# A change to a kernel

A Trainium2 kernel in raw Bass. Each change is traced through the code before it is run; then its result is given, and at the end why.

## The inputs

From the reference program:

~~~python
kernel_name = 'mk_conv_preact_d2_conv_nchw256_r4_df77d2'
~~~

The reference program's inputs, by name, type and shape:

~~~text
x: float32 [8, 64, 16, 16]
L0_conv_in_proj_w: float32 [324, 64]
L0_conv_conv_w: float32 [128, 4]
L0_conv_conv_b: float32 [128]
L0_conv_dt_bias: float32 [4]
L0_conv_A_log: float32 [4]
L0_conv_D: float32 [4]
L0_conv_norm_w: float32 [64]
L0_conv_out_proj_w: float32 [64, 128]
L0_conv_se_w1: float32 [16, 64]
L0_conv_se_b1: float32 [16]
L0_conv_se_w2: float32 [64, 16]
L0_conv_se_b2: float32 [64]
L1_conv_bn1_g: float32 [64]
L1_conv_bn1_b: float32 [64]
L1_conv_bn1_m: float32 [64]
L1_conv_bn1_v: float32 [64]
L1_conv_conv1_w: float32 [64, 64, 3, 3]
L1_conv_bn2_g: float32 [64]
L1_conv_bn2_b: float32 [64]
L1_conv_bn2_m: float32 [64]
L1_conv_bn2_v: float32 [64]
L1_conv_conv2_w: float32 [64, 64, 3, 3]
L1_conv_threshold: float32 [1]
~~~

## The kernel

This version passes the check below. Parts that the changes do not touch are left out, as marked.

~~~python
from contextlib import ExitStack
import numpy as np
import concourse.bass as bass
from concourse import mybir
ALU = mybir.AluOpType
ACT = mybir.ActivationFunctionType
AX = mybir.AxisListType
F32 = mybir.dt.float32
BF16 = mybir.dt.bfloat16
P = 128
BATCH, CH, SIDE = 8, 64, 16
TOK = SIDE * SIDE
HALF_B = BATCH // 2
COLS = HALF_B * TOK
BANK = 512
HEADS, HDIM, NST, TAPS = 4, 16, 32, 4
CHUNK = 64
TILES = BATCH * TOK // P
IH = TILES * HEADS
PSIDE = SIDE + 2
W33 = 9 * CH
PARTS = 3
GRP = 16
GROUPS = IH // GRP
SELK = 2 * PARTS * GRP
# ... lines 26 to 31 left out
V_CWX, V_CBX = 0, 4
V_CWB, V_CBB = 5, 9
V_CWC, V_CBC = 10, 14
V_D, V_NW = 15, 16
V_G1, V_B1, V_M1, V_V1 = 17, 18, 19, 20
V_G2, V_B2, V_M2, V_V2 = 21, 22, 23, 24
V_SB1, V_SB2 = 25, 26
V_TH = 27
# ... lines 40 to 47 stand in the diff
B_N = 672
def build(nc, x, wa, wb, vec, cst, c1n, c1t, c2t, out):
    with ExitStack() as ctx:
        def sb(name, shape, dt=F32):
            return ctx.enter_context(nc.sbuf_tensor(name, shape, dt))
        def sem(name):
            return ctx.enter_context(nc.semaphore(name))
# ... lines 55 to 57 left out
        vc = sb("vc", [P, V_N])
        cs = sb("cs", [P, K_N])
# ... lines 60 to 62 left out
        ident = cs[:, K_ID:K_ID + P]
        pair = vc[:, V_PAIR:V_PAIR + P]
        half_ones = cs[:, K_HALF:K_HALF + P]
# ... lines 66 to 73 left out
        nbias = sb("nbias", [P, HALF_B])
        mhalf = sb("mhalf", [P, HALF_B])
        xc = sb("xc", [P, HALF_B, TOK])
# ... lines 77 to 83 stand in the diff
        dta = sb("dta", [P, IH])
        dtb = sb("dtb", [P, IH])
        dtz = sb("dtz", [P, IH])
        dtp = sb("dtp", [P, IH])
        dt = sb("dt", [P, IH])
        aexp = sb("aexp", [P, HEADS])
        dam = sb("dam", [P, P])
        rem = sb("rem", [P, IH])
        damp = sb("damp", [P, GROUPS, 2, PARTS, GRP], BF16)
# ... lines 93 to 114 stand in the diff
        g0 = sb("g0", [P, COLS])
        yp = sb("yp", [P, TILES, CH])
        y1 = sb("y1", [P, COLS])
        yg = sb("yg", [P, COLS])
        ysq = sb("ysq", [P, COLS])
        ms = sb("ms", [P, TILES])
        sd = sb("sd", [P, TILES])
        r0 = sb("r0", [P, TILES])
# ... lines 123 to 151 left out
        sc = sb("sc", [P, 64])
        bnp = sb("bnp", [P, 8])
        ps = ctx.enter_context(nc.psum_tensor("ps", [P, 8, BANK], F32))
# ... lines 155 to 170 stand in the diff
        xs_proj, b_proj, c_proj, dt_proj, z_proj, z0_proj, x0_proj = (
            sem(n) for n in ("xs_proj", "b_proj", "c_proj", "dt_proj", "z_proj", "z0_proj", "x0_proj"))
        x_tap0, x_tap1, x_two_taps, x_conv0, x_conv1, b_tap, c_tap, b_conv, c_conv, x_silu, b_silu, c_silu = (
# ... lines 174 to 188 stand in the diff
        s4_ready, f1_ready, f1_sb, f2_ready, sg_ready, x1_ready = (
            sem(n) for n in ("s4_ready", "f1_ready", "f1_sb", "f2_ready", "sg_ready", "x1_ready"))
        relu1, h1_ready, conv1, relu2, h2_ready, conv2, o_done = (
            sem(n) for n in ("relu1", "h1_ready", "conv1", "relu2", "h2_ready", "conv2", "o_done"))
        clipped, a4_ready, aw_ready, w_mm, w_dve, w_act = (sem(n) for n in ("clipped", "a4_ready", "aw_ready", "w_mm", "w_dve", "w_act"))
        std_ready, w_norm, w_int, wq_ready, bn_ready, norm_w_ready = (
            sem(n) for n in ("std_ready", "w_norm", "w_int", "wq_ready", "bn_ready", "norm_w_ready"))
        block = ctx.enter_context(nc.Block())
        tiles = [(j, b, k) for j in range(2) for b in range(2) for k in range(2)]
        def tile(j, b, k, h=0):
            return 8 * j + 4 * b + 2 * k + h
        def wide(ap, n):
            return ap.unsqueeze(2).broadcast_to([ap.shape[0], ap.shape[1], n])
# ... lines 202 to 213 left out
        def _(pe):
            mul = nc.tensor.matmul
# ... lines 216 to 230 left out
            for j in range(2):
                for b in range(2):
# ... lines 233 to 236 left out
                    for k in range(2):
                        col = HEADS * tile(j, b, k)
# ... lines 239 to 245 left out
            mul(ps[:, STAT, 0:1], pair, aw[:, 0:1], start=True, stop=True).then_inc(w_mm, 1)
            for m in range(2):
                mul(ps[:, XS[m], :], wa_sb[:, A_XS:A_XS + P], u[:, 2 * m:2 * m + 2, :], start=True, stop=True).then_inc(xs_proj, 1)
            pe.wait_ge(w_dve, 1)
            mul(ps[0:CH, STAT, 80:81], one_row, mxr[:, :], start=True, stop=True)
            mul(ps[CH:P, STAT, 80:81], one_row, mxr[:, :], start=True, stop=True).then_inc(w_mm, 1)
            for bank, col, done in ((BB, A_B, b_proj), (CB, A_C, c_proj)):
                for q in range(4):
                    j = q % 2
                    at = col + P * j + 32 * q
                    last = mul(ps[32 * q:32 * q + 32, bank, :], wa_sb[:, at:at + 32], u[:, 2 * j:2 * j + 2, :],
                               start=True, stop=True)
                last.then_inc(done, 1)
# ... lines 259 to 273 stand in the diff
                if g >= 2:
                    pe.wait_ge(scanned, g - 1)
                j, i4 = divmod(g, 4)
                o = ps[:, SPREAD[g % 2], :].rearrange("p (b h t) -> p b h t", b=2, t=CHUNK)
# ... lines 278 to 287 stand in the diff
                    for k in range(2):
                        col = P * (2 * b + k)
                        last = nc.tensor.transpose(ps[:, XTB[j], col:col + P], xc[:, 2 * j + b, P * k:P * k + P], ident)
                last.then_inc(xt_ready, 1)
            pe.wait_ge(rows_sb, 1)
            pe.wait_ge(b_tap, 4)
            spread_rows(0)
            def gate_z(m):
                mul(ps[:, Z0B[m], :], wb_sb[:, B_Z0:B_Z0 + P], u[:, 2 * m:2 * m + 2, :], start=True, stop=True).then_inc(z0_proj, 1)
            def gate_x(m):
                mul(ps[:, X0B[m], :], wb_sb[:, B_X0:B_X0 + P], u[:, 2 * m:2 * m + 2, :], start=True, stop=True).then_inc(x0_proj, 1)
            pe.wait_ge(ld_wb, 16)
            pe.wait_ge(silu_z, 1)
# ... lines 301 to 312 stand in the diff
            spread_rows(3)
            spread_rows(4)
# ... lines 315 to 405 stand in the diff
                for b in bs:
# ... lines 407 to 415 stand in the diff
                    last = mul(ps[:, SSQ[j], 2 * t:2 * t + 2], ysq[:, at], half_ones[:, 0:P:CH], start=True, stop=True)
                last.then_inc(ssq_ready, 1)
                for t in range(4):
                    at = slice(BANK * j + P * t, BANK * j + P * t + P)
                    last = mul(ps[:, OUT_T[j], P * t:P * t + P], yg[:, at], wo2[:, :], start=True, stop=True)
# ... lines 421 to 464 left out
            conv(ps[:, C2[0], :], wk2, h2, slice(0, 2)).then_inc(conv2, 1)
            pe.wait_ge(h2_ready, 3)
            for b in (2, 3):
                conv(ps[:, C2[b - 1], 0:TOK], wk2, h2, slice(b, b + 1)).then_inc(conv2, 1)
        @block.scalar
        def _(act):
            go = nc.scalar.activation
            act.dma_start(x_sb[:, 2:4, :], x[:, 2:4, :]).then_inc(ld_x1, 16)
# ... lines 473 to 483 stand in the diff
            for b in (1, 3):
                go(u[:, b, :], x_sb[:, b, :], ACT.Identity, scale=rstd[:, b:b + 1], bias=nbias[:, b:b + 1]).then_inc(u_act, 1)
            act.wait_ge(dt_neg, 1)
            go(dtb[:, :], dta[:, :], ACT.Exp).then_inc(dt_exp, 1)
            for m in range(2):
                act.wait_ge(xs_proj, m + 1)
                go(xc[:, 2 * m:2 * m + 2, :], ps[:, XS[m], :].rearrange("p (b t) -> p b t", b=2), ACT.Identity,
                   scale=vc[:, V_CWX + TAPS - 1:V_CWX + TAPS], bias=vc[:, V_CBX:V_CBX + 1])
            act.wait_ge(b_proj, 1)
            b_src = ps[:, BB, :].rearrange("p (b t) -> p b t", b=2)
            go(bc[:, :, :], b_src, ACT.Identity, scale=vc[:, V_CWB + TAPS - 1:V_CWB + TAPS], bias=vc[:, V_CBB:V_CBB + 1]).then_inc(b_tap, 1)
            go(btap[:, 0, :, :], b_src, ACT.Copy, scale=vc[:, V_CWB:V_CWB + 1]).then_inc(b_tap, 1)
            act.wait_ge(c_proj, 1)
            go(cc[:, :, :], ps[:, CB, :].rearrange("p (b t) -> p b t", b=2), ACT.Identity,
               scale=vc[:, V_CWC + TAPS - 1:V_CWC + TAPS], bias=vc[:, V_CBC:V_CBC + 1]).then_inc(c_tap, 1)
            act.wait_ge(w_dve, 2)
            go(sc[:, 25:26], sc[:, 24:25], ACT.Exp).then_inc(w_act, 1)
            act.wait_ge(zero_dam, 1)
            act.wait_ge(dt_ready, 1)
# ... lines 503 to 508 stand in the diff
                act.wait_ge(z_proj, m + 1)
                go(sz[:, BANK * m:BANK * m + BANK], ps[:, ZB[m], :], ACT.Silu).then_inc(silu_z, 1)
            for k in range(TAPS - 1):
                go(xtap1[:, k, :, :], ps[:, XS[1], :].rearrange("p (b t) -> p b t", b=2), ACT.Copy,
                   scale=vc[:, V_CWX + k:V_CWX + k + 1]).then_inc(x_tap1, 1)
                if k == 1:
                    go(xtap0[:, :, :], ps[:, XS[0], :].rearrange("p (b t) -> p b t", b=2), ACT.Copy,
                       scale=vc[:, V_CWX + 2:V_CWX + 3]).then_inc(x_tap0, 1)
# ... lines 517 to 545 stand in the diff
                if m == 1:
                    act.wait_ge(z0_proj, 2)
# ... lines 548 to 558 stand in the diff
                act.wait_ge(w_int, c + 1)
                for h in range(2):
                    s = slice(64 * h, 64 * h + 64)
                    go(wk[s, :, h, :], w[s, :].rearrange("p (a c) -> p a c", c=CH), ACT.Copy, scale=2.0, bias=-LEVELS).then_inc(wq_ready, 1)
            for j in range(2):
                act.wait_ge(yg_ready, j + 1)
                go(ysq[:, BANK * j:BANK * j + BANK], yg[:, BANK * j:BANK * j + BANK], ACT.Square).then_inc(ysq_ready, 1)
            for j in range(2):
                act.wait_ge(ms_ready, j + 1)
                go(sd[:, 8 * j:8 * j + 8], ms[:, 8 * j:8 * j + 8], ACT.Sqrt).then_inc(sd_ready, 1)
            go(preload[:, :], vc[:, V_V1:V_V1 + 1], ACT.Sigmoid)
            act.wait_ge(std_ready, 1)
            for c, (w, ld) in enumerate(((w1t, ld_w1t), (w2t, ld_w2t))):
                act.wait_ge(ld, 16)
                go(w[:, :], w[:, :], ACT.Identity, scale=sc[:, 40 + c:41 + c], bias=sc[:, 44 + c:45 + c]).then_inc(w_norm, 1)
# ... lines 574 to 583 left out
            for turn, bs in enumerate(IMAGES):
                n_b = bs.stop - bs.start
                act.wait_ge(conv1, turn + 1)
                go(qc[:, bs, :], ps[:, C1[turn], 0:TOK * n_b].rearrange("p (b t) -> p b t", b=n_b), ACT.Relu,
                   scale=bnp[:, 2:3], bias=bnp[:, 3:4]).then_inc(relu2, 1)
        @block.vector
        def _(dve):
            n = [0]
            def seal(ins):
                n[0] += 1
                ins.then_inc(dve_step, 1)
                dve.wait_ge(dve_step, n[0])
            vec_ = nc.vector
            ts, tt, stt = vec_.tensor_scalar, vec_.tensor_tensor, vec_.scalar_tensor_tensor
            def channel_stats(turn):
# ... lines 599 to 602 left out
                tt(msq[:, :], mv[:, :, 0], mv[:, :, 0], ALU.mult).then_inc(msq_ready, 1)
            def group_stats(bank, col, turn):
                g = ps[:, bank, col:col + 2 * HALF_B].rearrange("p (b e) -> p b e", e=2)
                dve.wait_ge(gm_ready, turn)
                seal(vec_.tensor_copy(gmean[:, :], g[:, :, 0]))
                seal(stt(gvar[:, :], gmean[:, :], -1.0, gmean[:, :], ALU.mult, ALU.mult))
                stt(gvar[:, :], g[:, :, 1], EPS, gvar[:, :], ALU.add, ALU.add).then_inc(var_ready, 1)
            def negative_bias(turn):
# ... lines 611 to 619 stand in the diff
                    last = vec_.bn_stats(st[:, b, :], x_sb[:, b, :])
            seal(last)
            channel_stats(1)
            dve.wait_ge(ld_w1n, 16)
            seal(vec_.tensor_reduce(aw[:, 0:1], w1n[:, :], AX.X, ALU.add, apply_absolute_value=True))
            group_stats(STAT, 0, 1)
            vec_.tensor_reduce(aw[:, 1:2], w1n[:, :], AX.X, ALU.max, apply_absolute_value=True).then_inc(aw_ready, 1)
            negative_bias(1)
            dve.wait_ge(nbias_ready, 1)
            for b in (0, 2):
                ts(u[:, b, :], x_sb[:, b, :], rstd[:, b:b + 1], nbias[:, b:b + 1], ALU.mult, ALU.add).then_inc(u_dve, 1)
# ... lines 631 to 678 left out
            def parts(step):
                for c2 in range(2):
# ... lines 681 to 689 left out
                    else:
                        ins = tt(damp[s, :, c2, 2, :], r3, damp[s, :, c2, 1, :], ALU.subtract).then_inc(parts_ready, 1)
                return ins
            dve.wait_ge(zero_dam, 1)
            dve.wait_ge(c_tap, 1)
            seal(c_earlier_tap(0))
            dve.wait_ge(da_ready, 2)
            seal(parts(0))
            dve.wait_ge(w_mm, 3)
            vec_.tensor_copy(sc[:, 12:15], ps[:, STAT, 96:99])
            seal(parts(1))
            vec_.reciprocal(sc[:, 15:16], sc[:, 12:13])
            seal(parts(2))
            ts(sc[:, 4:6], sc[:, 13:15], sc[:, 15:16], None, ALU.mult)
# ... lines 704 to 715 stand in the diff
            def products(g):
# ... lines 717 to 726 stand in the diff
            dve.wait_ge(x_tap0, 1)
            seal(x_earlier_tap(0))
            products(2)
# ... lines 730 to 732 left out
            vec_.tensor_copy(sc[:, 18:20], ps[:, STAT, 112:114]).then_inc(w_dve, 1)
# ... lines 734 to 736 left out
            xdz_v = xdz[:, :, :, :, :].rearrange("p i (r e) a d -> p i r e a d", e=2)
            def dt_x(j):
                dve.wait_ge(xt_ready, 2 - j)
                src = ps[:, XTB[j], :].rearrange("p (i r e d) -> p i r e d", r=2, e=2, d=HDIM)
                for e in range(2):
                    i8 = slice(8 * j, 8 * j + 8)
# ... lines 743 to 814 stand in the diff
                vec_.tensor_reduce(g0s[:, 2 * j:2 * j + 2], g0[:, BANK * j:BANK * j + BANK].rearrange("p (b t) -> p b t", b=2),
                                   AX.X, ALU.add).then_inc(g0_sum, 1)
            gate_sums(0)
            gated_y(1)
            def mean_square(j):
                dve.wait_ge(ssq_ready, j + 1)
                ts(ms[:, 8 * j:8 * j + 8], ps[:, SSQ[j], 0:8], 1.0 / CH, EPS, ALU.mult, ALU.add).then_inc(ms_ready, 1)
            mean_square(0)
            gate_sums(1)
            for j in range(2):
                at = slice(8 * j, 8 * j + 8)
# ... lines 826 to 901 left out
        def _(pool):
            n = [0]
            def seal(ins):
                n[0] += 1
                ins.then_inc(pool_step, 1)
                pool.wait_ge(pool_step, n[0])
            gp = nc.gpsimd
            seal(gp.memset(mhalf[:, :], -0.5))
# ... lines 910 to 922 stand in the diff
            gp.tensor_scalar(sel[:, :, :].rearrange("p e (c s) -> p (e c) s", c=2), wide(cs[0:SELK, K_SEL:K_SEL + 2 * GRP], CHUNK),
                             1.0, 0.0, ALU.mult, ALU.add).then_inc(sel_ready, 1)
            pool.wait_ge(sel_ready, 2)
            gp.tensor_scalar(delta[:, :].rearrange("p (e t) -> p e t", t=CHUNK),
# ... lines 927 to 932 stand in the diff
                d = TAPS - 1 - k
                pool.wait_ge(b_tap, k + 2)
                ins = gp.tensor_tensor(bc[:, :, d:], bc[:, :, d:], btap[:, k, :, 0:TOK - d], ALU.add)
# ... lines 936 to 951 left out
            gp.tensor_tensor(xc[:, 0:2, 1:], xc[:, 0:2, 1:], xtap0[:, :, 0:TOK - 1], ALU.add).then_inc(x_conv0, 1)
            pool.wait_ge(x_conv0, 1)
            pool.wait_ge(ld_vec, 16)
            pool.wait_ge(ld_wb, 16)
# ... lines 956 to 972 stand in the diff
                gp.tensor_tensor(g0[:, at], sg0[:, at], x0_sb[:, at], ALU.mult).then_inc(gated0, 1)
                pool.wait_ge(gated0, m + 1)
            gp.memset(h2[:, :, :, :], 0.0).then_inc(zero_conv, 1)
            pool.wait_ge(zero_conv, 1)
            pool.wait_ge(w_dve, 4)
            seal(gp.memset(sc[:, 32:34], 0.5))
            seal(gp.memset(sc[:, 34:36], -1.0))
# ... lines 980 to 1013 left out
def constants():
    c = np.zeros((P, K_N), np.float32)
    r = np.arange(P)
    c[:, K_ID:K_ID + P] = np.eye(P)
# ... lines 1018 to 1030 stand in the diff
    k, n = w.shape
    o = np.zeros((2, k, 2, n), w.dtype)
    o[0, :, 0] = w
    o[1, :, 1] = w
    return o.reshape(2 * k, 2 * n)
def kernel(x, L0_conv_in_proj_w, L0_conv_conv_w, L0_conv_conv_b, L0_conv_dt_bias, L0_conv_A_log, L0_conv_D, L0_conv_norm_w,
# ... lines 1037 to 1045 left out
    for col, w in ((A_B, wt[:, 256:288]), (A_C, wt[:, 288:320])):
        for j in range(2):
            for h in range(2):
                at = col + P * j + 64 * h + 32 * j
# ... lines 1050 to 1062 left out
    for col, s, rep in ((V_CWX, slice(0, 64), 2), (V_CWB, slice(64, 96), 4), (V_CWC, slice(96, 128), 4)):
        vec[:, col:col + TAPS] = np.tile(cw[s], (rep, 1))
        vec[:, col + TAPS] = np.tile(cb[s], rep)
    vec[:, V_D] = np.tile(np.repeat(np.asarray(L0_conv_D), HDIM), 2)
    for col, a in ((V_NW, L0_conv_norm_w), (V_G1, L1_conv_bn1_g), (V_B1, L1_conv_bn1_b), (V_M1, L1_conv_bn1_m),
                   (V_V1, L1_conv_bn1_v), (V_G2, L1_conv_bn2_g), (V_B2, L1_conv_bn2_b), (V_M2, L1_conv_bn2_m),
                   (V_V2, L1_conv_bn2_v), (V_SB2, L0_conv_se_b2)):
        vec[:, col] = np.tile(np.asarray(a), 2)
# ... lines 1071 to 1077 left out
    arrays = {
        "x_in": np.asarray(x).reshape(2, HALF_B, CH, TOK).transpose(0, 2, 1, 3).reshape(P, HALF_B, TOK),
        "wa_in": wa, "wb_in": wb, "vec_in": vec, "cst_in": constants(),
        "c1n_in": np.tile(w1.reshape(CH, W33), (2, 1)),
        "c1t_in": np.tile(w1.transpose(1, 2, 3, 0).reshape(CH, W33), (2, 1)),
        "c2t_in": np.tile(w2.transpose(1, 2, 3, 0).reshape(CH, W33), (2, 1)),
# ... lines 1084 to 1091 left out
~~~

## The check

Each version is built for the chip and then run in the instruction-level simulator with its race detector on. The run must end, and the outputs must be finite and agree with the reference within bounds. A version can fail by a data race, a semaphore race, a deadlock, NaN or inf, wrong values, a read of memory that it has not written, or a refusal by the build. The simulator fills memory that was never written with NaN and refuses most reads of bytes that still belong to an earlier tile.

## Change 1, to the kernel above

~~~diff
--- before.py
+++ after.py
@@ -40,8 +40,9 @@
 V_DTB, V_ALOG = 28, 32
 V_PAIR = 36
 V_N = 36 + P
-K_ID, K_HALF, K_ROW, K_ES, K_EM, K_DELTA, K_SEL = 0, 128, 256, 320, 448, 480, 544
-K_N = 576
+K_ID, K_HALF, K_ROW, K_DELTA, K_SEL = 0, 128, 256, 320, 384
+K_N = 416
+L_PRE, L_1, L_2, L_3, L_N = 0, 64, 128, 160, 192
 A_XS, A_B, A_C, A_DT, A_Z = 0, 128, 384, 640, 648
 A_N = 776
 B_Z0, B_X0, B_O1, B_O2, B_F1, B_F2 = 0, 128, 256, 384, 512, 544
@@ -77,7 +78,6 @@
         bc = sb("bc", [P, 2, TOK])
         cc = sb("cc", [P, 2, TOK])
         csilu = sb("csilu", [P, 2, TOK])
-        cblk = sb("cblk", [P, 2, 4, 4, CHUNK])
         btap = sb("btap", [P, TAPS - 1, 2, TOK])
         xtap1 = sb("xtap1", [P, TAPS - 1, 2, TOK])
         dtx = sb("dtx", [P, IH])
@@ -93,22 +93,22 @@
         rsel = sb("rsel", [P, CHUNK], BF16)
         sel = sb("sel", [SELK, GRP, P], BF16)
         rows3 = sb("rows3", [SELK, GROUPS, CHUNK], BF16)
-        zrow = sb("zrow", [P, CHUNK])
-        prow = sb("prow", [P, CHUNK])
-        emr = sb("emr", [P, 32])
-        pt = sb("pt", [P, IH])
+        onesq = sb("onesq", [P, P])
+        upto = sb("upto", [P, P])
+        after = sb("after", [P, P])
+        after2 = sb("after2", [P, P])
+        lx = sb("lx", [P, L_N])
+        dl1 = sb("dl1", [P, IH])
+        dl23 = sb("dl23", [P, 2, 4, 8])
         delta = sb("delta", [P, BANK])
         ell = sb("ell", [P, 2, 4, 2, HEADS, CHUNK])
-        l_end = sb("l_end", [P, TILES, HEADS])
         gsb = sb("gsb", [P, TILES, CHUNK])
-        mm = sb("mm", [P, TILES, HEADS, 2, CHUNK])
+        mm = sb("mm", [P, TILES, HEADS, CHUNK])
         bt = sb("bt", [P, 4, 4, NST])
         xdz = sb("xdz", [P, TILES, HEADS, 2, HDIM])
-        x2 = sb("x2", [P, TILES, HEADS, HDIM])
+        x2a = sb("x2a", [CH, TILES, HEADS, HDIM])
+        x2b = sb("x2b", [P, 2, 4, 2, CH])
         hc = sb("hc", [P, 3, 2, CH])
-        htmp = sb("htmp", [P, 2, CH])
-        eb = sb("eb", [P, 32])
-        hblk = sb("hblk", [P, 3, 2, 2, 2, CH])
         zbf = sb("zbf", [P, BANK], BF16)
         sz = sb("sz", [P, COLS])
         sg0 = sb("sg0", [P, COLS])
@@ -155,16 +155,16 @@
         XS, BB, CB, DTB, ZB, STAT, WARM = (0, 1), 2, 3, 4, (5, 6), 7, 6
         SPREAD, XTB = (2, 3), (0, 1)
         GB, BTB = (5, 6), 7
-        Z0B, X0B = (5, 7), (6, 4)
-        SB, YA, YI, OUT_T, SSQ, PO = (2, 3), (0, 1), (5, 6), (5, 6), (2, 3), (4, 7)
+        Z0B, X0B = (5, 7), (6, 5)
+        HB, YA, YI, OUT_T, SSQ, PO = 4, ((0, 1), (2, 3)), (5, 6), (5, 6), (0, 2), (4, 7)
         SE, C1, C2 = (0, 1), (7, 2, 3), (5, 6, 2)
         IMAGES = (slice(1, 2), slice(0, 1), slice(2, 4))
         ld_x0, ld_x1, ld_wa, ld_vec, ld_cst, ld_wb = (sem(n) for n in ("ld_x0", "ld_x1", "ld_wa", "ld_vec", "ld_cst", "ld_wb"))
         ld_w1n, ld_w1t, ld_w2t = (sem(n) for n in ("ld_w1n", "ld_w1t", "ld_w2t"))
         st_out = sem("st_out")
         dve_step, pool_step = sem("dve_step"), sem("pool_step")
-        zero_bf, zero_dam, zero_m_dve, zero_mm, zero_xdz, zero_h, zero_c, zero_conv, zero_wk = (
-            sem(n) for n in ("zero_bf", "zero_dam", "zero_m_dve", "zero_mm", "zero_xdz", "zero_h", "zero_c", "zero_conv", "zero_wk"))
+        zero_bf, zero_dam, zero_xdz, zero_conv, zero_wk, masks_ready = (
+            sem(n) for n in ("zero_bf", "zero_dam", "zero_xdz", "zero_conv", "zero_wk", "masks_ready"))
         sel_ready, delta_ready = sem("sel_ready"), sem("delta_ready")
         mv_ready, msq_ready, gm_ready, var_ready, rstd_ready, nbias_ready, u_dve, u_act = (
             sem(n) for n in ("mv_ready", "msq_ready", "gm_ready", "var_ready", "rstd_ready", "nbias_ready", "u_dve", "u_act"))
@@ -174,15 +174,15 @@
             sem(n) for n in ("x_tap0", "x_tap1", "x_two_taps", "x_conv0", "x_conv1", "b_tap", "c_tap", "b_conv", "c_conv", "x_silu", "b_silu", "c_silu"))
         a_ready, dt_arg, dt_neg, dt_exp, dt_ready, da_ready, parts_ready = (
             sem(n) for n in ("a_ready", "dt_arg", "dt_neg", "dt_exp", "dt_ready", "da_ready", "parts_ready"))
-        row_ready, rows_sb, prow_ready, emr_ready, pt_ready, pt_sb = (
-            sem(n) for n in ("row_ready", "rows_sb", "prow_ready", "emr_ready", "pt_ready", "pt_sb"))
-        spread, scanned, le_ready = sem("spread"), sem("scanned"), sem("le_ready")
+        row_ready, rows_sb, sums_ready, lx_ready, dl_ready = (
+            sem(n) for n in ("row_ready", "rows_sb", "sums_ready", "lx_ready", "dl_ready"))
+        spread, scanned = sem("spread"), sem("scanned")
         silu_z, z0_silu, gate_sb, gated0 = sem("silu_z"), sem("z0_silu"), sem("gate_sb"), sem("gated0")
-        g_ready, g_sb, m_dve, m_pool = sem("g_ready"), sem("g_sb"), sem("m_dve"), sem("m_pool")
+        g_half, g_ready, g_sb, m_ready, yi_half = (sem(n) for n in ("g_half", "g_ready", "g_sb", "m_ready", "yi_half"))
         xt_ready, bt_ready, bt_sb, xd_ready, x2_ready = (
             sem(n) for n in ("xt_ready", "bt_ready", "bt_sb", "xd_ready", "x2_ready"))
-        s_ready, h_ready, hb_dve, hb_act, yi_ready, yp_ready, ya_ready = (
-            sem(n) for n in ("s_ready", "h_ready", "hb_dve", "hb_act", "yi_ready", "yp_ready", "ya_ready"))
+        s_ready, h_ready, yi_ready, yp_ready, ya_ready = (
+            sem(n) for n in ("s_ready", "h_ready", "yi_ready", "yp_ready", "ya_ready"))
         yg_ready, ysq_ready, out_t, ssq_ready, ms_ready, sd_ready, on_ready, o_ready = (
             sem(n) for n in ("yg_ready", "ysq_ready", "out_t", "ssq_ready", "ms_ready", "sd_ready", "on_ready", "o_ready"))
         rr_ready, g0_sum, osum_ready = sem("rr_ready"), sem("g0_sum"), sem("osum_ready")
@@ -259,15 +259,24 @@
             pe.wait_ge(w_dve, 2)
             mul(ps[:, STAT, 96:99], half_ones, sc[:, 8:11], start=True, stop=True).then_inc(w_mm, 1)
             keep_warm(4)
+            pe.wait_ge(dt_arg, 1)
+            pe.wait_ge(masks_ready, 1)
+            pe.wait_ge(dt_ready, 1)
+            by_k = dtp[:, :].rearrange("p (m k e) -> p m k e", k=2, e=8)
+            sums = ps[:, DTB, CHUNK:CHUNK + L_N]
+            pairs = sums[:, L_2:L_N].rearrange("p (z m e) -> p z m e", z=2, e=8)
+            mul(sums[:, L_PRE:L_PRE + IH], upto[:, :], dtp[:, :], start=True, stop=True)
+            mul(sums[:, L_1:L_1 + IH], after[:, :], dtp[:, :], start=True, stop=True)
+            mul(pairs[:, 0], after2[:, :], by_k[:, :, 0, :], start=True, stop=True)
+            mul(pairs[:, 1], after2[:, :], by_k[:, :, 0, :], start=True, stop=False)
+            mul(pairs[:, 1], half_ones[:, 0:1].broadcast_to([P, P]), by_k[:, :, 1, :], start=False, stop=True).then_inc(sums_ready, 1)
             for m in range(2):
                 mul(ps[:, ZB[m], :], wa_sb[:, A_Z:A_Z + P], u[:, 2 * m:2 * m + 2, :], start=True, stop=True).then_inc(z_proj, 1)
-            pe.wait_ge(dt_arg, 1)
-            pe.wait_ge(da_ready, 2)
-            mul(ps[:, DTB, 256:320], dam[:, :], cs[:, K_DELTA:K_DELTA + CHUNK], start=True, stop=True)
+            pe.wait_ge(lx_ready, 1)
             pe.wait_ge(parts_ready, 2)
             pe.wait_ge(sel_ready, 2)
             for g in range(GROUPS):
-                last = mul(ps[0:SELK, DTB, CHUNK * g:CHUNK * g + CHUNK],
+                last = mul(ps[0:SELK, DTB, 256 + CHUNK * g:256 + CHUNK * g + CHUNK],
                            damp[:, g, :, :, :].rearrange("p c a e -> p (c a e)"), rsel[:, :], start=True, stop=True)
             last.then_inc(row_ready, 1)
             def spread_rows(g):
@@ -278,10 +287,17 @@
                 for head in range(HEADS):
                     last = mul(o[:, :, head, :], sel[:, HEADS * i4 + head, :], rows3[:, 2 * j:2 * j + 2, :], start=True, stop=True)
                 last.then_inc(spread, 1)
-            def inner_products(b, c):
-                k, c2 = divmod(c, 2)
-                return mul(ps[64 * c2:64 * c2 + 64, GB[b], 256 * k:256 * k + 256], bc[:, b, CHUNK * c:CHUNK * c + CHUNK],
-                           cblk[:, b, c, :, :], start=True, stop=True)
+            def inner_products(q):
+                h, j = divmod(q, 2)
+                s = slice(32 * q, 32 * q + 32)
+                for b in range(2):
+                    for c in range(4):
+                        k, c2 = divmod(c, 2)
+                        t = slice(CHUNK * c, CHUNK * c + CHUNK)
+                        col = CHUNK * (4 * b + 2 * k + h)
+                        last = mul(ps[64 * c2:64 * c2 + 64, GB[j], col:col + CHUNK], bc[s, b, t], csilu[s, b, t],
+                                   start=True, stop=True, tile_position=(32 * q, 64 * c2))
+                last.then_inc(g_half if h == 0 else g_ready, 1)
             def x_to_tokens(j):
                 pe.wait_ge(x_silu, 2 - j)
                 for b in range(2):
@@ -301,12 +317,6 @@
             gate_z(0)
             pe.wait_ge(c_conv, 1)
             spread_rows(1)
-            pe.wait_ge(prow_ready, 1)
-            for c2 in range(2):
-                mul(ps[64 * c2:64 * c2 + 64, DTB, 384:384 + IH], prow[:, :], cs[:, K_ID + IH * c2:K_ID + IH * c2 + IH],
-                    start=True, stop=True)
-            pe.wait_ge(emr_ready, 1)
-            mul(ps[:, DTB, 448:480], cs[:, K_ES:K_ES + P], emr[:, :], start=True, stop=True).then_inc(pt_ready, 1)
             spread_rows(2)
             pe.wait_ge(w_dve, 3)
             mul(ps[:, STAT, 112:114], half_ones, sc[:, 16:18], start=True, stop=True).then_inc(w_mm, 1)
@@ -315,91 +325,93 @@
             spread_rows(5)
             pe.wait_ge(silu_z, 2)
             pe.wait_ge(z0_silu, 1)
-            pe.wait_ge(c_silu, 4)
+            pe.wait_ge(c_silu, 1)
             pe.wait_ge(b_silu, 1)
-            def inner_pair(part):
-                b, c = divmod(2 * part, 4)
-                inner_products(b, c)
-                inner_products(b, c + 1).then_inc(g_ready, 1)
-            inner_pair(0)
+            for q in range(2):
+                inner_products(q)
+            for j in range(2):
+                pe.wait_ge(g_half, j + 1)
+                inner_products(2 + j)
             spread_rows(6)
-            inner_pair(1)
             spread_rows(7)
             x_to_tokens(1)
-            inner_pair(2)
-            inner_pair(3)
             pe.wait_ge(w_dve, 4)
             for b in range(2):
                 for k in range(2):
                     last = nc.tensor.transpose(ps[:, BTB, P * (2 * b + k):P * (2 * b + k) + P], bc[:, b, P * k:P * k + P], ident)
             last.then_inc(bt_ready, 1)
             x_to_tokens(0)
-            pe.wait_ge(g_sb, 4)
+            pe.wait_ge(g_sb, 2)
             gate_x(0)
             pe.wait_ge(bt_sb, 1)
-            pe.wait_ge(pt_sb, 2)
             gate_z(1)
+            gate_x(1)
+            pe.wait_ge(rows_sb, 1)
+            pe.wait_ge(x2_ready, 6)
+            for b in range(2):
+                for q in range(4):
+                    h, j = divmod(q, 2)
+                    o = ps[32 * q:32 * q + 32, HB, :].rearrange("p (c b e) -> p c b e", b=2, e=CH)[:, :, b, :]
+                    for c in (1, 2):
+                        mul(o[:, c], bt[:, 2 * b, q, :], x2b[:, c - 1, 2 * j + b, h, :], start=(b == 0 and c == 1), stop=False)
+            for b in range(2):
+                for q in range(4):
+                    h, j = divmod(q, 2)
+                    o = ps[32 * q:32 * q + 32, HB, :].rearrange("p (c b e) -> p c b e", b=2, e=CH)[:, :, b, :]
+                    for c in (0, 2):
+                        k = c // 2
+                        last = mul(o[:, c], bt[0:CH, 2 * b + k, q, :], x2a[:, tile(j, b, k, h), :, :], start=False,
+                                   stop=(b == 1 and c == 2), tile_position=(0, 32 * q))
+            last.then_inc(s_ready, 1)
+            def inside(j, b):
+                for c2 in range(2):
+                    s = slice(64 * c2, 64 * c2 + 64)
+                    for k in range(2):
+                        for e in range(2):
+                            for h in range(2):
+                                for pr in range(2):
+                                    q0 = 64 * h + 32 * pr
+                                    i, head = tile(j, b, k, h), 2 * pr + e
+                                    col = CHUNK * (2 * b + k)
+                                    mul(ps[q0:q0 + 32, YA[j][c2], col:col + CHUNK], xdz[s, i, head, :, :], mm[s, i, head, :],
+                                        start=(b, k, e) == (0, 0, 0), stop=False, tile_position=(64 * c2, q0))
+            pe.wait_ge(xd_ready, 4)
+            pe.wait_ge(m_ready, 1)
+            inside(0, 0)
+            pe.wait_ge(gate_sb, 2)
+            pe.wait_ge(h_ready, 1)
+            for h in range(2):
+                for j in range(2):
+                    q = 2 * h + j
+                    s = slice(32 * q, 32 * q + 32)
+                    if h == 1:
+                        pe.wait_ge(yi_half, j + 1)
+                    for b in range(2):
+                        for c in range(1, 4):
+                            k, c2 = divmod(c, 2)
+                            col = CHUNK * (4 * b + 2 * k + h)
+                            last = mul(ps[64 * c2:64 * c2 + 64, YI[j], col:col + CHUNK], csilu[s, b, CHUNK * c:CHUNK * c + CHUNK],
+                                       hc[s, c - 1, b, :], start=True, stop=True, tile_position=(32 * q, 64 * c2))
+                    last.then_inc(yi_half if h == 0 else yi_ready, 1)
+            pe.wait_ge(m_ready, 2)
+            inside(0, 1)
+            def from_states(j):
+                pe.wait_ge(yp_ready, 2 * j + 2)
+                for b in range(2):
+                    for c in range(1, 4):
+                        k, c2 = divmod(c, 2)
+                        s = slice(64 * c2, 64 * c2 + 64)
+                        col = CHUNK * (2 * b + k)
+                        i = tile(j, b, k)
+                        last = mul(ps[:, YA[j][c2], col:col + CHUNK], yp[s, i:i + 2, :].rearrange("p h e -> p (h e)"),
+                                   ident[s, s], start=False, stop=(b, c) in ((1, 2), (1, 3)), tile_position=(64 * c2, 0))
+                last.then_inc(ya_ready, 1)
             pe.wait_ge(scanned, 8)
-            pe.wait_ge(x2_ready, 4)
-            for c in range(3):
-                k, c2 = divmod(c, 2)
-                for b in range(2):
-                    for q in range(4):
-                        i = tile(q % 2, b, k, q // 2)
-                        col = (k * 2 + b) * CH
-                        last = mul(ps[32 * q:32 * q + 32, SB[c2], col:col + CH], bt[64 * c2:64 * c2 + 64, 2 * b + k, q, :],
-                                   x2[64 * c2:64 * c2 + 64, i, :, :], start=True, stop=True, tile_position=(64 * c2, 32 * q))
-            last.then_inc(s_ready, 1)
-            gate_x(1)
-            def inside(j, b):
-                for k in range(2):
-                    for e in range(2):
-                        for h in range(2):
-                            for pr in range(2):
-                                q0 = 64 * h + 32 * pr
-                                i, head = tile(j, b, k, h), 2 * pr + e
-                                col = P * (2 * b + k)
-                                mul(ps[q0:q0 + 32, YA[j], col:col + P], xdz[:, i, head, :, :], mm[:, i, head, :, :],
-                                    start=(b, k, e) == (0, 0, 0), stop=False)
-            pe.wait_ge(xd_ready, 4)
-            pe.wait_ge(m_dve, 1)
-            pe.wait_ge(m_pool, 1)
-            inside(0, 0)
-            pe.wait_ge(m_dve, 2)
-            pe.wait_ge(m_pool, 2)
-            inside(0, 1)
-            pe.wait_ge(gate_sb, 1)
-            pe.wait_ge(hb_dve, 2)
-            pe.wait_ge(hb_act, 2)
-            pe.wait_ge(c_silu, 5)
-            for j in range(2):
-                for b in range(2):
-                    for c in range(4):
-                        k, c2 = divmod(c, 2)
-                        col = P * (2 * b + k)
-                        o = ps[64 * c2:64 * c2 + 64, YI[j], col:col + P]
-                        if c == 0:
-                            last = mul(o, zbf[:, 0:CHUNK], zbf[:, 0:P], start=True, stop=True)
-                        else:
-                            last = mul(o, csilu[:, b, CHUNK * c:CHUNK * c + CHUNK], hblk[:, c - 1, b, j, :, :], start=True, stop=True)
-                last.then_inc(yi_ready, 1)
-            def from_states(j):
-                pe.wait_ge(yp_ready, j + 1)
-                for b in range(2):
-                    for k in range(2):
-                        col = P * (2 * b + k)
-                        i = tile(j, b, k)
-                        last = mul(ps[:, YA[j], col:col + P], yp[:, i:i + 2, :].rearrange("p h e -> p (h e)"), ident,
-                                   start=False, stop=(b, k) == (1, 1))
-                last.then_inc(ya_ready, 1)
-            pe.wait_ge(m_dve, 3)
-            pe.wait_ge(m_pool, 3)
+            pe.wait_ge(m_ready, 3)
             inside(1, 0)
             from_states(0)
-            pe.wait_ge(m_dve, 4)
-            pe.wait_ge(m_pool, 4)
+            pe.wait_ge(m_ready, 4)
             inside(1, 1)
-            pe.wait_ge(h_ready, 1)
             from_states(1)
             def gated_share(m, bs=(0, 1)):
                 pe.wait_ge(gated0, m + 1)
@@ -407,9 +419,8 @@
                     mul(ps[:, PO[m], TOK * b:TOK * b + TOK], wb_sb[:, B_O1:B_O1 + P],
                         g0[:, BANK * m + TOK * b:BANK * m + TOK * b + TOK], start=(b == 0), stop=False)
             pe.wait_ge(norm_w_ready, 1)
-            pe.wait_ge(h_ready, 1)
             for j in range(2):
-                pe.wait_ge(yp_ready, 2)
+                pe.wait_ge(yp_ready, 4)
                 pe.wait_ge(ysq_ready, j + 1)
                 for t in range(4):
                     at = slice(BANK * j + P * t, BANK * j + P * t + P)
@@ -473,11 +484,6 @@
             act.dma_start(w1n[:, :], c1n).then_inc(ld_w1n, 16)
             act.dma_start(cs[:, :], cst).then_inc(ld_cst, 16)
             act.dma_start(wb_sb[:, :], wb).then_inc(ld_wb, 16)
-            act.wait_ge(zero_bf, 1)
-            go(cblk[:, :, :, :, :].rearrange("p b c q t -> p (b c) (q t)"),
-               zbf[:, 0:4 * CHUNK].unsqueeze(1).broadcast_to([P, 8, 4 * CHUNK]), ACT.Copy).then_inc(zero_c, 1)
-            go(hblk[:, :, :, :, :, :].rearrange("p c b j h e -> p (c b) (j h e)"),
-               zbf[:, 0:4 * CH].unsqueeze(1).broadcast_to([P, 6, 4 * CH]), ACT.Copy).then_inc(zero_h, 1)
             act.wait_ge(ld_vec, 16)
             go(aexp[:, :], vc[:, V_ALOG:V_ALOG + HEADS], ACT.Exp).then_inc(a_ready, 1)
             act.wait_ge(nbias_ready, 1)
@@ -503,6 +509,8 @@
             for c2 in range(2):
                 s = slice(64 * c2, 64 * c2 + 64)
                 go(dam[s, IH * c2:IH * c2 + IH], dtp[s, :], ACT.Exp, scale=-1.0).then_inc(da_ready, 1)
+            act.wait_ge(sums_ready, 1)
+            go(lx[:, :], ps[:, DTB, CHUNK:CHUNK + L_N], ACT.Exp, scale=-1.0).then_inc(lx_ready, 1)
             for k in range(1, TAPS - 1):
                 go(btap[:, k, :, :], b_src, ACT.Copy, scale=vc[:, V_CWB + k:V_CWB + k + 1]).then_inc(b_tap, 1)
             for m in range(2):
@@ -517,29 +525,17 @@
             act.wait_ge(b_conv, 1)
             go(bc[:, :, :], bc[:, :, :], ACT.Silu).then_inc(b_silu, 1)
             act.wait_ge(c_conv, 1)
-            act.wait_ge(zero_c, 1)
-            for q in range(4):
-                s = slice(32 * q, 32 * q + 32)
-                go(cblk[s, :, :, q, :], cc[s, :, :].rearrange("p b (c t) -> p b c t", t=CHUNK), ACT.Silu).then_inc(c_silu, 1)
+            go(csilu[:, :, :], cc[:, :, :], ACT.Silu).then_inc(c_silu, 1)
             act.wait_ge(z0_proj, 1)
             go(sg0[:, 0:BANK], ps[:, Z0B[0], :], ACT.Silu).then_inc(z0_silu, 1)
             def x_silu_of(m, done):
                 act.wait_ge(done, 1)
                 go(xc[:, 2 * m:2 * m + 2, :], xc[:, 2 * m:2 * m + 2, :], ACT.Silu).then_inc(x_silu, 1)
             x_silu_of(1, x_conv1)
-            act.wait_ge(pt_ready, 1)
-            go(pt[:, :], ps[:, DTB, 384:384 + IH], ACT.Copy).then_inc(pt_sb, 1)
-            go(eb[:, :], ps[:, DTB, 448:480], ACT.Copy).then_inc(pt_sb, 1)
-            def g_out(b):
-                act.wait_ge(g_ready, 2 * b + 2)
-                o = gsb[:, :, :].rearrange("p (j b k h) t -> p b k h j t", j=2, b=2, k=2)[:, b]
-                src = ps[:, GB[b], :].rearrange("p (k h j t) -> p k h j t", k=2, h=2, j=2)
-                for k in range(2):
-                    go(o[:, k], src[:, k], ACT.Copy).then_inc(g_sb, 1)
-            g_out(0)
-            go(csilu[:, :, :], cc[:, :, :], ACT.Silu).then_inc(c_silu, 1)
+            for j in range(2):
+                act.wait_ge(g_ready, j + 1)
+                go(gsb[:, 8 * j:8 * j + 8, :].rearrange("p i t -> p (i t)"), ps[:, GB[j], :], ACT.Copy).then_inc(g_sb, 1)
             x_silu_of(0, x_conv0)
-            g_out(1)
             act.wait_ge(bt_ready, 1)
             go(bt[:, :, :, :].rearrange("p c q n -> p (c q n)"), ps[:, BTB, :], ACT.Copy).then_inc(bt_sb, 1)
             for m in range(2):
@@ -548,11 +544,8 @@
                     go(sg0[:, BANK:COLS], ps[:, Z0B[1], :], ACT.Silu)
                 act.wait_ge(x0_proj, m + 1)
                 go(x0_sb[:, BANK * m:BANK * m + BANK], ps[:, X0B[m], :], ACT.Copy).then_inc(gate_sb, 1)
-            act.wait_ge(h_ready, 1)
-            act.wait_ge(zero_h, 1)
-            for q in (2, 3):
-                s = slice(32 * q, 32 * q + 32)
-                go(hblk[s, :, :, q % 2, q // 2, :], hc[s, :, :, :], ACT.Copy).then_inc(hb_act, 1)
+            act.wait_ge(s_ready, 1)
+            go(hc[:, :, :, :].rearrange("p c b e -> p (c b e)"), ps[:, HB, 0:6 * CH], ACT.Copy).then_inc(h_ready, 1)
             go(preload[:, :], vc[:, V_V1:V_V1 + 1], ACT.Sqrt)
             def signed_weights(c, w, wk):
                 act.wait_ge(zero_wk, 2)
@@ -611,9 +604,7 @@
                 dve.wait_ge(rstd_ready, turn)
                 stt(nbias[:, :], gmean[:, :], -1.0, rstd[:, :], ALU.mult, ALU.mult).then_inc(nbias_ready, 1)
             vec_.memset(ones[:, :], 1.0)
-            seal(vec_.memset(zrow[:, :], 0.0))
             vec_.memset(zbf[:, :], 0.0).then_inc(zero_bf, 1)
-            vec_.memset(mm[0:64, 0:TILES // 2, :, 1, :], 0.0).then_inc(zero_m_dve, 1)
             for m, ld in enumerate((ld_x0, ld_x1)):
                 dve.wait_ge(ld, 16)
                 for b in (2 * m, 2 * m + 1):
@@ -704,12 +695,15 @@
             parts(3)
             seal(c_earlier_tap(1))
             tt(sc[:, 6:8], wmv[:, :, 0], sc[:, 4:6], ALU.subtract)
+            dve.wait_ge(lx_ready, 1)
+            tt(dl1[0:CH, :], dt[0:CH, :], lx[0:CH, L_1:L_1 + IH], ALU.mult)
+            dt_k0 = dt[:, :].rearrange("p (m k e) -> p m k e", k=2, e=8)[:, :, 0, :]
+            tt(dl23[:, :, :, :], dt_k0.unsqueeze(1).broadcast_to([P, 2, 4, 8]),
+               lx[:, L_2:L_N].rearrange("p (z m e) -> p z m e", z=2, e=8), ALU.mult).then_inc(dl_ready, 1)
+            dve.wait_ge(dl_ready, 1)
+            seal(tt(sc[:, 6:8], sc[:, 6:8], sc[:, 6:8], ALU.mult))
             dve.wait_ge(row_ready, 1)
-            vec_.tensor_copy(rows3[:, :, :], ps[0:SELK, DTB, 0:256].rearrange("p (g t) -> p g t", t=CHUNK)).then_inc(rows_sb, 1)
-            vec_.tensor_tensor_scan(prow[:, :], ps[:, DTB, 256:320], zrow[:, :], 1.0, ALU.mult, ALU.add).then_inc(prow_ready, 1)
-            dve.wait_ge(prow_ready, 1)
-            seal(tt(sc[:, 6:8], sc[:, 6:8], sc[:, 6:8], ALU.mult))
-            ts(emr[:, :], cs[:, K_EM:K_EM + 32], prow[:, CHUNK - 1:CHUNK], None, ALU.mult).then_inc(emr_ready, 1)
+            vec_.tensor_copy(rows3[:, :, :], ps[0:SELK, DTB, 256:512].rearrange("p (g t) -> p g t", t=CHUNK)).then_inc(rows_sb, 1)
             c_earlier_tap(2).then_inc(c_conv, 1)
             seal(tt(sc[:, 6:8], sc[:, 6:8], wmv[:, :, 1], ALU.add))
             ts(sc[:, 16:18], sc[:, 6:8], sc[:, 8:9], float(W33), ALU.mult, ALU.mult).then_inc(w_dve, 1)
@@ -717,10 +711,6 @@
                 dve.wait_ge(spread, g + 1)
                 dst = ell[:, g // 4, g % 4, :, :, :].rearrange("p b h t -> p (b h t)")
                 vec_.tensor_tensor_scan(dst, ps[:, SPREAD[g % 2], :], delta[:, :], 0.0, ALU.mult, ALU.add).then_inc(scanned, 1)
-            def chunk_decays(j):
-                dve.wait_ge(scanned, 4 * j + 4)
-                return vec_.tensor_copy(l_end[:, 8 * j:8 * j + 8, :].rearrange("p (b i) h -> p b i h", b=2),
-                                        ell[:, j, :, :, :, CHUNK - 1].rearrange("p i b h -> p b i h"))
             dve.wait_ge(delta_ready, 1)
             products(0)
             products(1)
@@ -743,72 +733,57 @@
                     tt(xdz_v[:, i8, :, e, e, :], src[:, :, :, e, :],
                        dt_v[:, i8, :, e].unsqueeze(3).broadcast_to([P, 8, 2, HDIM]), ALU.mult).then_inc(xd_ready, 1)
             products(7)
-            chunk_decays(0)
-            chunk_decays(1).then_inc(le_ready, 1)
-            l_end_v = l_end[:, :, :].rearrange("p i (r e) -> p i r e", e=2)
-            x2_v = x2[:, :, :, :].rearrange("p i (r e) d -> p i r e d", e=2)
             def x_to_end(j):
-                i8 = slice(8 * j, 8 * j + 8)
-                dve.wait_ge(xd_ready, 4 - 2 * j)
-                for e in range(2):
-                    tt(x2_v[:, i8, :, e, :], xdz_v[:, i8, :, e, e, :], l_end_v[:, i8, :, e].unsqueeze(3).broadcast_to([P, 8, 2, HDIM]),
-                       ALU.mult).then_inc(x2_ready, 1)
+                x_t = ps[:, XTB[j], :].rearrange("p (b k e d) -> p b k e d", b=2, k=2, d=HDIM)
+                tt(x2a[:, 8 * j:8 * j + 8, :, :].rearrange("p i e d -> p (i e) d"),
+                   ps[0:CH, XTB[j], :].rearrange("p (e d) -> p e d", d=HDIM),
+                   wide(dl1[0:CH, 32 * j:32 * j + 32], HDIM), ALU.mult).then_inc(x2_ready, 1)
+                for z in range(2):
+                    tt(x2b[:, z, 2 * j:2 * j + 2, :, :].rearrange("p b h (e d) -> p b (h e) d", d=HDIM), x_t[:, :, 0],
+                       dl23[:, z, 2 * j:2 * j + 2, :].unsqueeze(3).broadcast_to([P, 2, 8, HDIM]), ALU.mult).then_inc(x2_ready, 1)
             dve.wait_ge(zero_xdz, 1)
+            dve.wait_ge(dl_ready, 1)
             dt_x(1)
-            dve.wait_ge(le_ready, 1)
             x_to_end(1)
             dt_x(0)
             x_to_end(0)
             dve.wait_ge(scanned, 8)
             def blocks(j, b):
                 i4 = slice(8 * j + 4 * b, 8 * j + 4 * b + 4)
-                g = gsb[0:64, i4, :].unsqueeze(2).broadcast_to([64, 4, HEADS, CHUNK])
-                tt(mm[0:64, i4, :, 0, :], ell[0:64, j, :, b, :, :], g, ALU.mult).then_inc(m_dve, 1)
-            dve.wait_ge(zero_mm, 1)
-            dve.wait_ge(zero_m_dve, 1)
-            dve.wait_ge(g_sb, 4)
+                g = gsb[:, i4, :].unsqueeze(2).broadcast_to([P, 4, HEADS, CHUNK])
+                tt(mm[:, i4, :, :], ell[:, j, :, b, :, :], g, ALU.mult).then_inc(m_ready, 1)
+            def decayed(j):
+                dve.wait_ge(yi_ready, j + 1)
+                y_t = ps[:, YI[j], :].rearrange("p (b k e d) -> p b k e d", b=2, k=2, d=HDIM)
+                y_o = yp[:, 8 * j:8 * j + 8, :].rearrange("p (b k h) (e d) -> p b k (h e) d", b=2, k=2, d=HDIM)
+                p_t = lx[:, 32 * j:32 * j + 32].rearrange("p (b k e) -> p b k e", b=2, k=2)
+                for k in range(2):
+                    s = slice(64 * (1 - k), P)
+                    w = 64 * (1 + k)
+                    tt(y_o[s, :, k], y_t[s, :, k], p_t[s, :, k].unsqueeze(3).broadcast_to([w, 2, 8, HDIM]),
+                       ALU.mult).then_inc(yp_ready, 1)
+            dve.wait_ge(g_sb, 2)
             blocks(0, 0)
             blocks(0, 1)
-            dve.wait_ge(s_ready, 1)
-            dve.wait_ge(pt_sb, 2)
-            sa = ps[:, SB[0], 0:256].rearrange("p (k b e) -> p k b e", k=2, b=2)
-            sbk = ps[:, SB[1], 0:128].rearrange("p (b e) -> p b e", b=2)
-            ebv = eb[:, :].rearrange("p (b c h) -> p b c h", b=2, c=4)
-            def decay(dst, src, c):
-                for b in range(2):
-                    last = tt(dst[:, b, :].rearrange("p (h e) -> p h e", e=HDIM), src[:, b, :].rearrange("p (h e) -> p h e", e=HDIM),
-                              wide(ebv[:, b, c, :], HDIM), ALU.mult)
-                seal(last)
-            seal(vec_.tensor_copy(hc[:, 0, :, :], sa[:, 0, :, :]))
-            decay(htmp, hc[:, 0, :, :], 1)
-            seal(tt(hc[:, 1, :, :], htmp[:, :, :], sbk, ALU.add))
-            decay(htmp, hc[:, 1, :, :], 2)
-            tt(hc[:, 2, :, :], htmp[:, :, :], sa[:, 1, :, :], ALU.add).then_inc(h_ready, 1)
-            dve.wait_ge(h_ready, 1)
-            dve.wait_ge(zero_h, 1)
-            for q in (0, 1):
-                s = slice(32 * q, 32 * q + 32)
-                vec_.tensor_copy(hblk[s, :, :, q % 2, q // 2, :], hc[s, :, :, :]).then_inc(hb_dve, 1)
-            def decayed(j):
-                dve.wait_ge(yi_ready, j + 1)
-                tt(yp[:, 8 * j:8 * j + 8, :].rearrange("p i (h e) -> p (i h) e", e=HDIM),
-                   ps[:, YI[j], :].rearrange("p (i e) -> p i e", e=HDIM), wide(pt[:, 32 * j:32 * j + 32], HDIM),
-                   ALU.mult).then_inc(yp_ready, 1)
+            blocks(1, 0)
+            decayed(0)
+            decayed(1)
+            blocks(1, 1)
             def gated_y(j):
                 at = slice(BANK * j, BANK * j + BANK)
                 dve.wait_ge(ya_ready, j + 1)
-                seal(stt(y1[:, at], xc[:, 2 * j:2 * j + 2, :].rearrange("p b t -> p (b t)"), vc[:, V_D:V_D + 1], ps[:, YA[j], :],
-                         ALU.mult, ALU.add))
+                y_o = y1[:, at].rearrange("p (m c t) -> p m c t", c=2, t=CHUNK)
+                x_i = xc[:, 2 * j:2 * j + 2, :].rearrange("p b (k c t) -> p (b k) c t", c=2, t=CHUNK)
+                for c2 in range(2):
+                    last = stt(y_o[:, :, c2, :], x_i[:, :, c2, :], vc[:, V_D:V_D + 1],
+                               ps[:, YA[j][c2], 0:4 * CHUNK].rearrange("p (m t) -> p m t", t=CHUNK), ALU.mult, ALU.add)
+                seal(last)
                 tt(yg[:, at], y1[:, at], sz[:, at], ALU.mult).then_inc(yg_ready, 1)
             def integer_weights(c, w):
                 dve.wait_ge(w_norm, c + 1)
                 seal(ts(w[:, :], w[:, :], 1.0, -1.0, ALU.min, ALU.max))
                 seal(ts(w[:, :], w[:, :], 1.0, LEVELS / 2, ALU.add, ALU.mult))
                 ts(w[:, :], w[:, :], MAGIC, MAGIC, ALU.add, ALU.subtract).then_inc(w_int, 1)
-            blocks(1, 0)
-            decayed(0)
-            decayed(1)
-            blocks(1, 1)
             gated_y(0)
             def gate_sums(j):
                 dve.wait_ge(gated0, j + 1)
@@ -910,13 +885,10 @@
             seal(gp.memset(dam[:, :], 0.0))
             gp.memset(damp[:, :, :, :, :], 0.0).then_inc(zero_dam, 1)
             pool.wait_ge(zero_dam, 1)
-            seal(gp.memset(mm[0:64, TILES // 2:TILES, :, 1, :], 0.0))
-            seal(gp.memset(mm[64:P, 0:TILES // 2, :, 0, :], 0.0))
+            seal(gp.memset(onesq[:, :], 1.0))
             pool.wait_ge(var_ready, 1)
             gp.tensor_tensor(rstd[:, :], gvar[:, :], mhalf[:, :], ALU.pow).then_inc(rstd_ready, 1)
             pool.wait_ge(rstd_ready, 1)
-            gp.memset(mm[64:P, TILES // 2:TILES, :, 0, :], 0.0).then_inc(zero_mm, 1)
-            pool.wait_ge(zero_mm, 1)
             pool.wait_ge(ld_cst, 16)
             gp.tensor_scalar(rsel[:, :], cs[:, K_ROW:K_ROW + CHUNK], 1.0, 0.0, ALU.mult, ALU.add).then_inc(sel_ready, 1)
             pool.wait_ge(sel_ready, 1)
@@ -927,6 +899,10 @@
                              cs[:, K_DELTA:K_DELTA + CHUNK].unsqueeze(1).broadcast_to([P, 8, CHUNK]),
                              1.0, 0.0, ALU.mult, ALU.add).then_inc(delta_ready, 1)
             pool.wait_ge(delta_ready, 1)
+            gp.affine_select(upto[:, :], half_ones, [[1, P]], ALU.is_ge, 0.0, base=0, channel_multiplier=-1)
+            gp.affine_select(after[:, :], half_ones, [[-1, P]], ALU.is_gt, 0.0, base=0, channel_multiplier=1)
+            gp.affine_select(after2[:, :], onesq[:, :], [[-1, P]], ALU.is_gt, 0.0, base=0, channel_multiplier=1).then_inc(masks_ready, 1)
+            pool.wait_ge(masks_ready, 1)
             gp.memset(xdz[:, :, :, :, :], 0.0).then_inc(zero_xdz, 1)
             pool.wait_ge(zero_xdz, 1)
             for k in range(TAPS - 1):
@@ -956,17 +932,6 @@
             gp.tensor_scalar(wo2[:, :], wb_sb[:, B_O2:B_O2 + P], vc[:, V_NW:V_NW + 1], None, ALU.mult).then_inc(norm_w_ready, 1)
             pool.wait_ge(norm_w_ready, 1)
             seal(gp.memset(h1[:, :, :, :], 0.0))
-            def blocks(j, b):
-                i4 = slice(8 * j + 4 * b, 8 * j + 4 * b + 4)
-                g = gsb[64:P, i4, :].unsqueeze(2).broadcast_to([64, 4, HEADS, CHUNK])
-                gp.tensor_tensor(mm[64:P, i4, :, 1, :], ell[64:P, j, :, b, :, :], g, ALU.mult).then_inc(m_pool, 1)
-            pool.wait_ge(g_sb, 4)
-            for unit in range(4):
-                pool.wait_ge(scanned, 4 * (unit // 2) + 4)
-                if unit > 0:
-                    pool.wait_ge(m_pool, unit)
-                blocks(unit // 2, unit % 2)
-            pool.wait_ge(m_pool, 4)
             pool.wait_ge(gate_sb, 2)
             for m in range(2):
                 at = slice(BANK * m, BANK * m + BANK)
@@ -1018,13 +983,8 @@
     c[:, K_HALF:K_HALF + P] = r[:, None] // 64 == r[None] // 64
     t = np.arange(CHUNK)
     c[:, K_ROW:K_ROW + CHUNK] = (r[:, None] % 64 == t) & (t > 0)
-    rc2, rj, rb, rk, rhalf, rh = r // 64, r // 32 % 2, r // 16 % 2, r // 8 % 2, r // 4 % 2, r % 4
-    rq = 2 * rhalf + rj
-    c[:, K_ES:K_ES + P] = rq[:, None] == r[None] // 32
-    m = np.arange(32)
-    c[:, K_EM:K_EM + 32] = (rb[:, None] == m // 16) & ((2 * rk + rc2)[:, None] == m // 4 % 4) & (rh[:, None] == m % 4)
     c[:, K_DELTA:K_DELTA + CHUNK] = r[:, None] % 64 == t
-    k = np.arange(SELK)
+    k, m = np.arange(SELK), np.arange(2 * GRP)
     c[0:SELK, K_SEL:K_SEL + 2 * GRP] = (k[:, None] % GRP == m // 2) & (k[:, None] // (PARTS * GRP) == m % 2)
     return c
 def twice(w):
~~~

### Trace

1. Hunks in order.
   - Constants: `K_ES`/`K_EM` go, `K_N = 416`, `L_*` offsets appear.
   - Buffers: `cblk`, `x2`, `hblk`, `htmp`, `pt`, `eb`, `prow`, `zrow`, `emr`, `l_end` go. `onesq`, `upto`, `after`, `after2`, `lx`, `dl1`, `dl23`, `x2a`, `x2b` come; `mm` halves.
   - Banks: `X0B=(6,5)`, `HB=4`, `YA=((0,1),(2,3))`, `SSQ=(0,2)`. Semaphores follow.
   - PE: decay sums in bank 4, row-tiled inner products, direct states, K=64 inside products, row-tiled `YI`, `from_states` without chunk 0.
   - ACT: `lx` exponential, one `csilu`, `gsb` copies, `hc` copy.
   - DVE: `dl1`/`dl23`, new `x_to_end`, full-height `blocks`, new `decayed` and `gated_y`.
   - Pool: three `affine_select` masks; its `blocks` go. Host constants shrink.

2. Constants. `K_DELTA` covers 320..383, `K_SEL` 384..415, so 416 fits. `m` lost its old definition but `k, m = np.arange(SELK), np.arange(2 * GRP)` restores it with 32 values. SBUF shrinks: `mm` loses 16 KiB per partition, `cblk` 8 KiB, `hblk` 6 KiB. Space closes.

3. Masks. `upto` keeps f - p >= 0 of `half_ones`, giving inclusive prefix sums per 64-token half; `after` keeps p > f in the half; `after2` keeps p > f over 128. `half_ones` is loaded (`pool.wait_ge(ld_cst, 16)`) and `onesq` is sealed. Only the third select increments `masks_ready`. Can PE read `upto` too early? The Trainium skill says Pool cores are not held back by one another between instructions, but each core takes its instructions in order, and completion needs all eight cores. So completion of the third implies every core finished the first two. The elsewhere-seen habit of waiting after each Pool instruction makes this a point of residual doubt about the detector, not a fault by the stated rule.

4. Sums in bank 4. PE waits `dt_arg`, `masks_ready`, `dt_ready`, then writes columns 64..255. The first four groups each start; `pairs[:, 1]` starts with `stop=False` and its next matmul adds to the same columns, with no start between. The stationary `half_ones[:, 0:1].broadcast_to([P, P])` selects rows 0..63, the tokens of chunk 2. ACT reads after `sums_ready`; PE waits `lx_ready` before writing rows at 256..511, so the bank is not shared at one time.
   Does the earlier wait on `dt_ready` block its producer? ACT's chain to its own `dt_ready` wait needs `xs_proj`, `b_proj`, `c_proj`, `w_dve` 2, all fed by PE work issued earlier. Lines 631 to 678, where `dt` and `dtp` are probably made, are left out; no printed cycle exists. Pool reaches the masks with `var_ready` and `ld_cst` only.

5. `dl1`, `dl23`. DVE waits `lx_ready`, which follows ACT, PE and `dt_ready`. `dt` as (m k e) is 4 x 2 x 8, with m = 2j+b and e = 4h+head, agreeing with `tile`. `dl_ready` is awaited before the next use. The `sc[:, 6:8]` square follows that wait as it followed `prow_ready`.

6. Inner products. q = 2h+j: q=0 and q=1 write banks 5 and 6 from row tiles 0 and 32; q=2 and q=3 write the same banks from rows 64 and 96. Row tiles may not write one bank together by the skill's PSUM page. `pe.wait_ge(g_half, j + 1)` stands before each second writer, and matmuls complete in order, so count 1 is q=0 and 2 is q=1. Prior readers of 5 and 6 are closed by `silu_z` 2 and `z0_silu` 1. Columns `CHUNK*(4b+2k+h)` match `gsb[:, 8j:8j+8]`. K=32 at row 96 is a listed tile position.

7. Gates. `gate_x(0)` writes 6 and `gate_x(1)` writes 5, both after `g_sb` 2. `gate_z(1)` writes 7 after `bt_sb`. ACT's order `x0_proj` 1, `z0_proj` 2, `x0_proj` 2 fits PE's order. `x_silu_of(0)` precedes ACT's `bt_ready` wait, and PE issues the `bt` transposes before `x_to_tokens(0)`. No cycle.

8. States. `x_to_end` increments `x2_ready` 3 times per j, so 6 is reached. For each quadrant, b=0, c=1 starts, clearing the bank's bits; c=2 and b=1 then overwrite clear columns. The second loop overwrites c=0 and adds to c=2. c=0 uses `x2a` k=0, c=1 uses both chunks of k=0, c=2 uses those decayed by chunk 2 plus k=1's first half. That is the recurrence. Could the K=128 and K=64 writes collide? Both start at row 0 and share the rows 0..63, so they are not disjoint row tiles. Bank 4's last reader is covered by `rows_sb`. ACT copies 6*64 = 384 columns, exactly `hc`.

9. Inside. For c2=0 the bank is `YA[j][0]` at rows 0..63; for c2=1 it is `YA[j][1]` at rows 64..127, so row tiles never share a bank. The start falls once per quadrant and bank (b=k=e=0); e=1 adds through the zero-padded `xdz`. Banks 0 and 1 were read by DVE: `x2_ready` 6 and `xd_ready` 4 cover both readers. Banks 2 and 3 wait for `scanned` 8. `mm` is now wholly written: `blocks` covers all 128 partitions, so no zero fill is needed.

10. `YI`. Banks 5 and 6 follow `gate_sb` 2. h=0 uses q=0,1; h=1 waits `yi_half` 1 and 2. Chunk 0 is unwritten: `decayed` reads k=0 only at partitions 64..127 (c=1) and k=1 at all (c=2,3). `from_states` reads c=1..3: the `yp` bytes of c=0 are never touched there. `yp_ready` goes 2 per j, matched by `2 * j + 2` and 4.
    Its last writes are c=2 for bank c2=0 and c=3 for c2=1, as the stop test says. `ident[s, s]` is 64 x 64 for K=64.

11. DVE order against PE: blocks (0,0), (0,1), (1,0), then `decayed(0)` needs `yi_ready` 1. PE reaches that with `m_ready` 1, `gate_sb` and `h_ready`; `decayed(1)` needs nothing later. PE's `from_states(0)` needs `yp_ready` 2, then `m_ready` 4. All supplied.

12. Tail. `gated_y` reads 256 columns of each half bank with m = 2b+k, matching `col`. `SSQ[0]=0` is written after `ysq_ready` 1, after `gated_y(0)` was sealed; bank 2 likewise after j=1. `PO` banks 4 and 7 follow `h_ready` and `gate_sb` 2. The `SE` lines on bank 0 are left out; the normalised output they presumably depend on passes through `ms_ready`.

13. Weighing: no fault is found. The riskiest access is PE's read of `upto` and `after` under the third select's increment, closed by completion over all eight in-order cores; next is the two-row-tile sharing of banks 5 and 6, closed by `g_half` and `yi_half`. The forecast is a pass.

Verdict before the run: it passes the check (chance of passing: 77 in 100).

### Result

The version passed the check. It also gave the right result on a Trainium2 chip.

## Why change 1 passed

A near version failed with a data race:

~~~text
RaceCondition: Single-core race (core 0)
READ(sc) without proper synchronization with prior op WRITE(sc) which is DVE instruction #63, but this READ is only synchronized with DVE instructions through #62.
Prior Instruction I-806 : DVE TensorTensor wait:S[dve_step]>=23 out=[dt.float32@sc_set+6:[[64, 128], [1, 2]]] in=[dt.float32@wmv_set:[[4, 128], [2, 2]], dt.float32@sc_set+4:[[64, 128], [1, 2]]] op=AluOpType.subtract 
Current Instruction I-810 : DVE TensorTensor out=[dt.float32@sc_set+6:[[64, 128], [1, 2]]] in=[dt.float32@sc_set+6:[[64, 128], [1, 2]], dt.float32@sc_set+6:[[64, 128], [1, 2]]] op=AluOpType.mult  update:S[dve_step]++1
~~~

From that version to this one (the hunks that bear on the fault; 6 others are left out):

~~~diff
--- before.py
+++ after.py
@@ -698,4 +701,5 @@
             tt(dl23[:, :, :, :], dt_k0.unsqueeze(1).broadcast_to([P, 2, 4, 8]),
                lx[:, L_2:L_N].rearrange("p (z m e) -> p z m e", z=2, e=8), ALU.mult).then_inc(dl_ready, 1)
+            dve.wait_ge(dl_ready, 1)
             seal(tt(sc[:, 6:8], sc[:, 6:8], sc[:, 6:8], ALU.mult))
             dve.wait_ge(row_ready, 1)
~~~

The most breakable place is a removed wait that had a second use. In `tt(sc[:, 6:8], wmv[:, :, 0], sc[:, 4:6], ALU.subtract)` nothing is incremented, and `seal(tt(sc[:, 6:8], sc[:, 6:8], sc[:, 6:8], ALU.mult))` reads that result. The kernel before the change was protected by `dve.wait_ge(prow_ready, 1)`, met by a later DVE instruction. The change deletes the scan and that wait. The new `dve.wait_ge(dl_ready, 1)` replaces it: `dl_ready` is incremented by the `dl23` multiply, issued after the subtract on the in-order Vector queue, so its completion covers the subtract.

The near version lacks only this wait at that spot. Its message names exactly the pair: I-806, the subtract writing `sc_set+6`, and I-810, the multiply reading it, "only synchronized with DVE instructions through #62" while the write is #63. Number 62 is likely the sealed `c_earlier_tap(1)`. `dve.wait_ge(lx_ready, 1)` does not help: ACT increments it, and no wait behind that increment covers the subtract.

The rule: a Vector read after a Vector write, with no explicit drain between them, needs a semaphore. The message enforces it; the Vector page states it too, but adds that one intervening DVE op removed the stale read on trn2. Here the `dl1` and `dl23` multiplies intervene, so chip harm from this pair in the near version is doubtful (not run).

The trace in hindsight. The forecast was right. Step 5 decided it: "The `sc[:, 6:8]` square follows that wait as it followed `prow_ready`", though it did not name the unsealed subtract whose result the wait protects. Step 13 ranked the Pool masks as riskiest, not this pair.



Recounted: `x2_ready` reaches 6, `yp_ready` 4, `hc` takes 384 columns, and `mm`, `cblk` and `hblk` shrink by 16, 8 and 6 KiB.

Step 4 rested partly on left-out lines for `dt` and `dtp`, and step 12 on left-out `SE` lines ("presumably"). The pass settles step 3's doubt about the detector. The reported chip run gave the right result.

To carry over. When a change deletes a same-engine Vector wait together with its producer, list every earlier unsealed write that the wait also covered, and find the new wait on a later Vector instruction that stands before each reader.
